# A change to a kernel

A Trainium2 kernel in Tile. Each change is traced through the code before it is run; then its result is given, and at the end why.

## The kernel

This version passes the check below. Parts that the changes do not touch are left out, as marked.

~~~python
import math
from contextlib import ExitStack
from types import SimpleNamespace
import concourse.bass as bass
import concourse.tile as tile
from concourse import mybir
from concourse.bass import ts
from concourse.masks import make_identity
from concourse._compat import with_exitstack
F32 = mybir.dt.float32
BF16 = mybir.dt.bfloat16
AF = mybir.ActivationFunctionType
ALU = mybir.AluOpType
AX = mybir.AxisListType
PSUM = bass.MemoryType.PSUM
P = 128
B, L, D = 64, 64, 256
NT = B * L
CH = 512
NCH = NT // CH
KD = D // P
CB = CH // L
NTT = NT // P
EPS = 1e-8
MAGIC = 12582912.0
def setup(ctx, tc, a):
    nc = tc.nc
    g = SimpleNamespace(nc=nc, tc=tc, a=a)
    const = ctx.enter_context(tc.tile_pool(name="const", bufs=1))
    g.psum = ctx.enter_context(tc.tile_pool(name="psum", bufs=4, space=PSUM))
    g.ident = const.tile([P, P], F32, name="ident")
    make_identity(nc, g.ident)
    g.identb = const.tile([P, P], BF16, name="identb")
    make_identity(nc, g.identb)
    g.xT = const.tile([P, KD, NT], F32, name="xT")
    for k in range(KD):
        nc.sync.dma_start(g.xT[:, k, :], a["xT"][ts(k, P), :])
    g.condT = const.tile([P, KD, B], F32, name="condT")
    nc.sync.dma_start(g.condT, a["condT"].rearrange("(k p) b -> p k b", p=P))
    return g
def bank(g, shape=(P, CH), dt=F32, tag="ps"):
    return g.psum.tile(list(shape), dt, tag=tag, name=tag)
def column(ap):
    return ap.unsqueeze(1)
def softplus(nc, z, t1, t2):
    nc.scalar.activation(t1, z, AF.Abs)
    nc.scalar.activation(t1, t1, AF.Exp, scale=-1.0)
    nc.vector.tensor_scalar(t2, t1, 1.0, None, ALU.add)
    nc.vector.scalar_tensor_tensor(t1, t2, 1.0, t1, ALU.subtract, ALU.subtract)
    nc.scalar.activation(t2, t2, AF.Ln)
    nc.vector.scalar_tensor_tensor(z, z, 0.0, t2, ALU.max, ALU.add)
    nc.vector.tensor_sub(z, z, t1)
def rsqrt(nc, v, r, t):
    nc.scalar.activation(r, v, AF.Sqrt)
    nc.vector.reciprocal(r, r)
    nc.vector.tensor_mul(t, r, r)
    nc.vector.tensor_mul(t, t, v)
    nc.vector.tensor_scalar(t, t, -0.5, 1.5, ALU.mult, ALU.add)
    nc.vector.tensor_mul(r, r, t)
def evict(nc, i, out, in_):
    if i % 2:
        nc.scalar.copy(out, in_)
    else:
        nc.vector.tensor_copy(out, in_)
def scan_weights(g, pool):
    nc, a = g.nc, g.a
    N = a["Ws"].shape[1]
    w = SimpleNamespace(N=N)
    w.Wp = pool.tile([P, KD, 2 * N], F32, name="Wp")
    nc.sync.dma_start(w.Wp, a["Wp"].rearrange("(k p) n -> p k n", p=P))
    w.Ws = pool.tile([P, KD, N], F32, name="Ws")
    nc.sync.dma_start(w.Ws, a["Ws"].rearrange("(k p) n -> p k n", p=P))
    w.conv_b = pool.tile([P, KD], F32, name="conv_b")
    nc.sync.dma_start(w.conv_b, a["conv_b"].rearrange("(k p) -> p k", p=P))
    w.Wo = pool.tile([P, D], F32, name="Wo")
    w.col = pool.tile([P, 5], F32, name="col")
# ... lines 77 to 79 left out
        for i, src in enumerate((a["bp"][0:N], a["bp"][N : 2 * N], a["bs"], a["A_log"], a["dt_log"])):
            nc.sync.dma_start(w.col[r, i : i + 1], column(src))
    w.bo = pool.tile([P, KD], F32, name="bo")
    nc.sync.dma_start(w.bo, a["bo"].rearrange("(k p) -> p k", p=P))
    return w
def conditioned_scan(g, w, keep):
    nc, tc, a = g.nc, g.tc, g.a
    N = w.N
    HB = B // 2
    cs = keep.tile([P, HB, L], F32, name="cs")
    with tc.tile_pool(name="cv", bufs=1) as cvp:
        cv = cvp.tile([P, B, P], F32, name="cv")
        with tc.tile_pool(name="toeplitz", bufs=1) as tp:
            T = tp.tile([P, L, P], F32, name="T")
            xl = tp.tile([P, B, P], F32, name="xl")
# ... lines 95 to 110 left out
        with tc.tile_pool(name="scan", bufs=1) as sp, tc.tile_pool(name="conv", bufs=2) as cp2:
            sB = sp.tile([P, HB, L], F32, name="sB")
            sC = sp.tile([P, HB, L], F32, name="sC")
            sU = sp.tile([P, HB, L], F32, name="sU")
            t1 = sp.tile([P, HB, L], F32, name="t1")
            t2 = sp.tile([P, HB, L], F32, name="t2")
            dec = sp.tile([P, HB, L], F32, name="dec")
            small = sp.tile([P, 4], F32, name="small")
# ... lines 119 to 125 left out
            for c in range(NCH):
                conv = cp2.tile([P, KD, CB, L], F32, name="conv")
# ... lines 128 to 160 left out
def attention_weights(g, pool):
# ... lines 162 to 164 left out
    w.Wq = pool.tile([P, KD, w.H * w.K], F32, name="Wq")
    nc.sync.dma_start(w.Wq, a["WqT"].rearrange("(k p) n -> p k n", p=P))
    w.Wk = pool.tile([P, KD, w.H * w.K], F32, name="Wk")
    nc.sync.dma_start(w.Wk, a["WkT"].rearrange("(k p) n -> p k n", p=P))
    w.Wv = pool.tile([P, KD, w.H * w.V], F32, name="Wv")
    nc.sync.dma_start(w.Wv, a["WvT"].rearrange("(k p) n -> p k n", p=P))
    w.Wout = pool.tile([P, w.H * w.V // P, D], F32, name="Wout")
    nc.sync.dma_start(w.Wout, a["WoutT"].rearrange("(k p) n -> p k n", p=P))
    w.mask = pool.tile([P, 8], F32, name="mask")
# ... lines 174 to 181 left out
def attention(g, ws, wa, cs):
    nc, tc = g.nc, g.tc
    N, H, V = ws.N, wa.H, wa.V
    cs2 = cs.rearrange("p b l -> p (b l)")
    with tc.tile_pool(name="at1", bufs=1) as p1, tc.tile_pool(name="at2", bufs=2) as p2:
        for c in range(NCH):
            r = slice((c // 4) * N, (c // 4 + 1) * N)
            y = p2.tile([P, KD, CH], F32, name="y")
# ... lines 190 to 194 left out
            kT = p2.tile([P, 2, CH], F32, name="kT")
            for hg in range(2):
# ... lines 197 to 199 left out
                q = p1.tile([P, CB, 8, L], F32, name=f"q{hg}")
# ... lines 201 to 211 left out
            oT = p2.tile([P, H // 2, CH], F32, name="oT")
            def scores(pr):
                E = p2.tile([P, H, L], F32, name="E")
                mx = p2.tile([P, H], F32, name="mx")
# ... lines 216 to 228 left out
                z = p2.tile([P, H], F32, name="z")
                nc.vector.tensor_reduce(z, E, AX.X, ALU.add)
                nc.vector.reciprocal(z, z)
                v = p2.tile([P, H, V], F32, name="v")
# ... lines 233 to 241 left out
                return E, v
            def values(pr, E, v):
                for j in range(2):
                    rj = slice(j * L, (j + 1) * L)
                    ps = bank(g, (P, H // 2, L), tag="acc")
                    for h in range(H):
                        nc.tensor.matmul(ps[ts(h % 2, V), h // 2, :], v[rj, h, :], E[rj, h, :], start=True, stop=True)
                    nc.scalar.copy(oT[:, :, ts(pr * 2 + j, L)], ps)
            def project():
                for k in range(KD):
                    ps = bank(g, tag="acc")
                    for i in range(H // 2):
                        nc.tensor.matmul(
                            ps, wa.Wout[:, i, ts(k, P)], oT[:, i, :], start=(i == 0), stop=(i == H // 2 - 1)
                        )
                    xc = g.xT[:, k, ts(c, CH)]
                    nc.vector.tensor_add(xc, xc, ps)
# ... lines 259 to 265 left out
def ffn0_weights(g, pool):
    nc, a = g.nc, g.a
    w = SimpleNamespace()
    w.F = a["ffn0_w1T"].shape[1]
    w.Wc = pool.tile([P, KD, D], F32, name="Wc")
    nc.sync.dma_start(w.Wc, a["cond2_w"].rearrange("(k p) n -> p k n", p=P))
    w.w1 = pool.tile([P, KD, w.F], F32, name="w1")
    nc.sync.dma_start(w.w1, a["ffn0_w1T"].rearrange("(k p) n -> p k n", p=P))
    w.w2 = pool.tile([P, w.F // P, D], F32, name="w2")
    nc.sync.dma_start(w.w2, a["ffn0_w2T"].rearrange("(k p) n -> p k n", p=P))
    w.n1 = pool.tile([P, D], F32, name="n1")
    nc.sync.dma_start(w.n1, a["norm1_w"].partition_broadcast(P))
    w.n2 = pool.tile([P, w.F], F32, name="n2")
    nc.sync.dma_start(w.n2, a["norm2_w"].partition_broadcast(P))
    w.act = pool.tile([P, 2], F32, name="act")
    nc.sync.dma_start(w.act[:, 0:1], a["act_scale"].partition_broadcast(P))
    nc.sync.dma_start(w.act[:, 1:2], a["act_bias"].partition_broadcast(P))
    return w
def ternary(g, pool, w, ones, name):
    nc = g.nc
    n = w.shape[1] * w.shape[2]
    wq = pool.tile([P, w.shape[1], w.shape[2]], BF16, name=f"{name}q")
    s = pool.tile([P, 2], F32, name=f"{name}s")
    nc.vector.tensor_reduce(s[:, 0:1], w, AX.XY, ALU.add, apply_absolute_value=True)
    ps = bank(g)
# ... lines 291 to 297 left out
def ffn0(g, w):
    nc, tc = g.nc, g.tc
    F = w.F
    NF = F // P
    TT = CH // P
    with (
        tc.tile_pool(name="f1", bufs=1) as p1,
        tc.tile_pool(name="f2", bufs=2) as p2,
    ):
        ones = p1.tile([P, P], F32, name="ones")
# ... lines 308 to 310 left out
        ys = p1.tile([P, KD, B], F32, name="ys")
        nc.vector.tensor_scalar(ys, g.condT, 1.0 / math.sqrt(D), None, ALU.mult)
        ysq = p1.tile([P, KD, B], F32, name="ysq")
        nc.vector.tensor_mul(ysq, ys, ys)
        wsq = p1.tile([P, KD, D], F32, name="wsq")
        nc.vector.tensor_mul(wsq, w.Wc, w.Wc)
        ps = bank(g)
        for k in range(KD):
            nc.tensor.matmul(ps[:B, :D], ysq[:, k, :], wsq[:, k, :], start=(k == 0), stop=(k == KD - 1))
        d = p1.tile([B, D], F32, name="d")
        d2 = p1.tile([B, 2, D], F32, name="d2")
        nc.vector.tensor_scalar(d2[:, 0, :], ps[:B, :D], EPS, None, ALU.add)
        rsqrt(nc, d2[:, 0, :], d, d2[:, 1, :])
        def row_stats(x, n):
            ss = p2.tile([P, TT], F32, name=f"ss{n}")
            sq = p2.tile([P, F], F32, name="sq")
            for t in range(TT):
                nc.scalar.activation(sq[:, :n], x[:, t, :], AF.Square, accum_out=ss[:, t : t + 1])
            rs = p2.tile([P, 2, TT], F32, name=f"rs{n}")
            nc.vector.tensor_scalar(ss, ss, 1.0 / n, EPS, ALU.mult, ALU.add)
            rsqrt(nc, ss, rs[:, 0, :], rs[:, 1, :])
            return rs[:, 0, :]
        def quantized(x, rs, wn, mean, n):
            for t in range(TT):
                nc.vector.scalar_tensor_tensor(x[:, t, :], x[:, t, :], rs[:, t : t + 1], wn, ALU.mult, ALU.mult)
            am = p2.tile([P, TT], F32, name=f"am{n}")
            nc.vector.tensor_reduce(am, x, AX.X, ALU.max, apply_absolute_value=True)
            nc.vector.tensor_scalar(am, am, 1e-5, None, ALU.max)
            sc = p2.tile([P, TT], F32, name=f"sc{n}")
            nc.vector.reciprocal(sc, am)
            nc.vector.tensor_scalar(sc, sc, 127.0, None, ALU.mult)
            back = p2.tile([P, TT], F32, name=f"back{n}")
            nc.vector.tensor_scalar(back, am, 1.0 / 127.0, mean, ALU.mult, ALU.mult)
            q = p2.tile([P, TT, n], BF16, name=f"q{n}")
# ... lines 345 to 348 left out
        def front(c, v):
            xs = p2.tile([P, KD, CB, L], F32, name="xs")
# ... lines 351 to 357 left out
            gm = p2.tile([P, TT, D], F32, name="gm")
            for t in range(TT):
# ... lines 360 to 366 left out
                dt = p2.tile([P, D], F32, name="dt")
# ... lines 368 to 378 left out
            qT = p2.tile([P, KD, CH], BF16, name="qT")
            nc.vector.tensor_copy(qT, pt)
            v.h = p2.tile([P, TT, F], F32, name="h")
# ... lines 382 to 392 left out
        def back(c, v):
# ... lines 394 to 396 left out
            for t in range(TT):
# ... lines 398 to 400 left out
                q2T = p2.tile([P, NF, P], BF16, name="q2T")
# ... lines 402 to 405 left out
                o = p2.tile([P, D], F32, name="o")
# ... lines 407 to 413 left out
        now = SimpleNamespace()
        for _ in front(0, now):
            pass
        for c in range(NCH):
# ... lines 418 to 422 left out
            for _ in pieces:
                pass
            now = after
def rnn_weights(g, pool):
    nc, a = g.nc, g.a
    w = SimpleNamespace()
    w.Wx = pool.tile([P, KD, D], F32, name="Wx")
    nc.sync.dma_start(w.Wx, a["rnn_Wx"].rearrange("(k p) n -> p k n", p=P))
    w.Wh = pool.tile([P, KD, D], F32, name="Wh")
    nc.sync.dma_start(w.Wh, a["rnn_Wh"].rearrange("(k p) n -> p k n", p=P))
    w.b = pool.tile([P, KD], F32, name="rb")
    nc.sync.dma_start(w.b, a["rnn_b"].rearrange("(k p) -> p k", p=P))
    return w
def rnn(g, w, hs):
    nc = g.nc
    xv = g.xT.rearrange("p k (b t) -> p k b t", t=L)
    for t in range(L):
        for o in range(KD):
            ps = bank(g, (P, B), tag=("ps", "acc")[o])
            for k in range(KD):
                nc.tensor.matmul(ps, w.Wx[:, k, ts(o, P)], xv[:, k, :, t], start=(k == 0), stop=False)
            for k in range(KD):
                prev = hs[:, k, :, t - 1] if t else g.condT[:, k, :]
                nc.tensor.matmul(ps, w.Wh[:, k, ts(o, P)], prev, start=False, stop=(k == KD - 1))
            nc.scalar.activation(hs[:, o, :, t], ps, AF.Tanh, bias=w.b[:, o : o + 1])
def mamba_weights(g, pool):
    nc, a = g.nc, g.a
    w = SimpleNamespace()
    w.I = a["m_xproj"].shape[0]
    w.S = a["m_A_log"].shape[1]
    w.R = a["m_W_dt"].shape[0]
    w.NI = w.I // P
    w.Win = pool.tile([P, KD, 2 * w.I], F32, name="Win")
    nc.sync.dma_start(w.Win, a["m_W_in"].rearrange("(k p) n -> p k n", p=P))
    w.Wxp = pool.tile([P, w.NI, w.R + 2 * w.S], F32, name="Wxp")
    nc.sync.dma_start(w.Wxp, a["m_xproj"].rearrange("(k p) n -> p k n", p=P))
    w.Wdt = pool.tile([w.R, w.I], F32, name="Wdt")
    nc.sync.dma_start(w.Wdt, a["m_W_dt"])
    w.Wout = pool.tile([P, w.NI, D], F32, name="mWout")
    nc.sync.dma_start(w.Wout, a["m_W_out"].rearrange("(k p) n -> p k n", p=P))
    w.taps = pool.tile([P, w.NI, 4], F32, name="taps")
    nc.sync.dma_start(w.taps, a["m_conv_w"].rearrange("(k p) n -> p k n", p=P))
    w.col = pool.tile([P, 3, w.NI], F32, name="mcol")
    for i, n in enumerate(("m_conv_b", "m_b_dt", "m_D")):
        nc.sync.dma_start(w.col[:, i, :], a[n].rearrange("(k p) -> p k", p=P))
    w.A = pool.tile([P, w.NI, w.S], F32, name="A")
    nc.sync.dma_start(w.A, a["m_A_log"].rearrange("(k p) n -> p k n", p=P))
    return w
def mamba(g, w, hs):
    nc, tc = g.nc, g.tc
    NI, S, R = w.NI, w.S, w.R
    W = R + 2 * S
    nc.scalar.activation(w.A, w.A, AF.Exp)
    nc.vector.tensor_scalar(w.A, w.A, -1.0, None, ALU.mult)
    hs2 = hs.rearrange("p k b t -> p k (b t)")
    seq = lambda t: t.rearrange("p (b l) -> p b l", l=L)
    with tc.tile_pool(name="m1", bufs=1) as p1, tc.tile_pool(name="m2", bufs=2) as p2:
        dAs = [p1.tile([P, NI, CB, L + 1], F32, name=f"dA{i}") for i in range(2)]
        hbs = [p1.tile([P, NI, CB, L + 1], F32, name=f"hb{i}") for i in range(3)]
        for t in (*dAs, *hbs):
            nc.gpsimd.memset(t[:, :, :, 0:1], 0.0)
        def head(c, v):
            tok = ts(c, CH)
            v.xc = p2.tile([P, NI, CH], F32, name="xc")
            v.sz = p2.tile([P, NI, CH], F32, name="sz")
            v.delta = p2.tile([P, NI, CH], F32, name="delta")
            v.dx = p2.tile([P, NI, CH], F32, name="dx")
            v.dbc = p2.tile([W, CH], F32, name="dbc")
            for i in range(NI):
                ps = bank(g)
                for k in range(KD):
                    nc.tensor.matmul(ps, w.Win[:, k, ts(i, P)], hs2[:, k, tok], start=(k == 0), stop=(k == KD - 1))
                acc = v.xc[:, i, :]
                nc.scalar.activation(acc, ps, AF.Identity, bias=w.col[:, 0, i : i + 1], scale=w.taps[:, i, 3:4])
                for s in range(1, 4):
                    to = seq(acc)[:, :, s:]
                    nc.vector.scalar_tensor_tensor(
                        to, seq(ps)[:, :, : L - s], w.taps[:, i, 3 - s : 4 - s], to, ALU.mult, ALU.add
                    )
                yield
            nc.scalar.activation(v.xc, v.xc, AF.Silu)
            for i in range(NI):
                ps = bank(g)
                for k in range(KD):
                    nc.tensor.matmul(ps, w.Win[:, k, ts(NI + i, P)], hs2[:, k, tok], start=(k == 0), stop=(k == KD - 1))
                nc.scalar.activation(v.sz[:, i, :], ps, AF.Silu)
            yield
            ps = bank(g)
            for i in range(NI):
                nc.tensor.matmul(ps[:W, :], w.Wxp[:, i, :], v.xc[:, i, :], start=(i == 0), stop=(i == NI - 1))
            nc.scalar.copy(v.dbc, ps[:W, :])
            yield
            for i in range(NI):
                ps = bank(g)
                nc.tensor.matmul(ps, w.Wdt[:, ts(i, P)], v.dbc[:R, :], start=True, stop=True)
                z = v.delta[:, i, :]
                nc.scalar.activation(z, ps, AF.Identity, bias=w.col[:, 1, i : i + 1])
                softplus(nc, z, p2.tile([P, CH], F32, name="t1"), p2.tile([P, CH], F32, name="t2"))
                nc.vector.tensor_mul(v.dx[:, i, :], z, v.xc[:, i, :])
                yield
        def broadcast(v, n):
            got = []
            for row in (R + n, R + S + n):
                ps = bank(g)
                nc.tensor.matmul(ps, g.ident[:W, row : row + 1].to_broadcast([W, P]), v.dbc, start=True, stop=True)
                got.append(seq(ps).unsqueeze(1).to_broadcast([P, NI, CB, L]))
            return got
        now = SimpleNamespace()
        for _ in head(0, now):
            pass
        bc = broadcast(now, 0)
        for c in range(NCH):
            after = SimpleNamespace()
            pieces = head(c + 1, after) if c + 1 < NCH else iter(())
            yp = [bank(g, tag="acc") for _ in range(NI)]
            for n in range(S):
                dA, hb = dAs[n % 2], hbs[(c * S + n) % 3]
                for i in range(NI):
                    nc.scalar.activation(
                        dA[:, i, :, 1:], seq(now.delta[:, i, :]), AF.Exp, scale=w.A[:, i, n : n + 1]
                    )
                hv = hb[:, :, :, 1:]
                hf = hb.rearrange("p i b l -> p (i b l)")
                nc.vector.tensor_tensor(hv, now.dx.rearrange("p i (b l) -> p i b l", l=L), bc[0], ALU.mult)
                nc.vector.tensor_tensor_scan(hf, dA.rearrange("p i b l -> p (i b l)"), hf, 0.0, ALU.mult, ALU.add)
                nc.vector.tensor_tensor(hv, hv, bc[1], ALU.mult)
                if n + 1 < S:
                    bc = broadcast(now, n + 1)
                for i in range(NI):
                    nc.tensor.matmul(yp[i], g.ident, hb[:, i, :, 1:], start=(n == 0), stop=(n == S - 1))
                next(pieces, None)
            for _ in pieces:
                pass
            if c + 1 < NCH:
                bc = broadcast(after, 0)
            xc = now.xc
            for i in range(NI):
                nc.vector.scalar_tensor_tensor(
                    xc[:, i, :], xc[:, i, :], w.col[:, 2, i : i + 1], yp[i], ALU.mult, ALU.add
                )
                nc.gpsimd.tensor_mul(xc[:, i, :], xc[:, i, :], now.sz[:, i, :])
            for k in range(KD):
                ps = bank(g)
                for i in range(NI):
                    nc.tensor.matmul(ps, w.Wout[:, i, ts(k, P)], xc[:, i, :], start=(i == 0), stop=(i == NI - 1))
                x = g.xT[:, k, ts(c, CH)]
                nc.vector.tensor_add(x, x, ps)
            now = after
NE = 8
def top2(g, pool, sel, rank):
    nc = g.nc
    msk = pool.tile([P, NTT, NE], F32, name="msk")
    one = pool.tile([P, NTT, NE], F32, name="one")
    m = pool.tile([P, NTT], F32, name="m")
    rk = rank.unsqueeze(1).to_broadcast([P, NTT, NE])
    wide = lambda t: t.unsqueeze(2).to_broadcast([P, NTT, NE])
    for i in range(2):
        to = (msk, one)[i]
        nc.vector.tensor_reduce(m, sel, AX.X, ALU.max)
        nc.vector.tensor_tensor(to, sel, wide(m), ALU.is_equal)
        nc.vector.tensor_tensor(to, to, rk, ALU.mult)
        nc.vector.tensor_reduce(m, to, AX.X, ALU.max)
        nc.vector.tensor_tensor(to, to, wide(m), ALU.is_equal)
        if i == 0:
            nc.vector.scalar_tensor_tensor(sel, msk, -3e38, sel, ALU.mult, ALU.add)
    nc.vector.tensor_add(msk, msk, one)
    return msk
def ranks(g, pool):
    rank = pool.tile([P, NE], F32, name="rank")
    for e in range(NE):
        g.nc.gpsimd.memset(rank[:, e : e + 1], float(NE - e))
    return rank
def spread(g, gates, c, e, tag="ps"):
    ps = bank(g, tag=tag)
    for t in range(CH // P):
        col = gates[:, c * (CH // P) + t, e : e + 1]
        g.nc.tensor.matmul(ps[:, ts(t, P)], col.to_broadcast([P, P]), g.ident, start=True, stop=True)
    return ps
def moe_weights(g, pool):
    nc, a = g.nc, g.a
    w = SimpleNamespace()
    w.Wr = pool.tile([P, 2 * KD, NE], F32, name="Wr")
    nc.sync.dma_start(w.Wr, a["moe_WrT"].rearrange("(k p) n -> p k n", p=P))
    w.rb = pool.tile([P, NE], F32, name="rbias")
    nc.sync.dma_start(w.rb, a["moe_rb"].partition_broadcast(P))
    for n in ("s1", "s3", "s2", "r1", "r2"):
        src = a[f"moe_{n}"]
        t = pool.tile([P, src.shape[0] // P, src.shape[1]], F32, name=f"moe_{n}")
        nc.sync.dma_start(t, src.rearrange("(k p) n -> p k n", p=P))
        setattr(w, n, t)
    return w
def moe(g, w, x2T):
    nc, tc = g.nc, g.tc
    with tc.tile_pool(name="e1", bufs=1) as p1, tc.tile_pool(name="e3", bufs=3) as p3:
        rank = ranks(g, p1)
        s = p1.tile([P, NTT, NE], F32, name="s")
        ps = bank(g, (P, NTT, NE))
        for t in range(NTT):
            for k in range(KD):
                nc.tensor.matmul(ps[:, t, :], g.xT[:, k, ts(t, P)], w.Wr[:, k, :], start=(k == 0), stop=False)
            for j in range(2):
                b = 2 * t + j
                for k in range(KD):
                    row = g.condT[:, k, b : b + 1].to_broadcast([P, L])
                    nc.tensor.matmul(ps[ts(j, L), t, :], row, w.Wr[:, KD + k, :], start=False, stop=(k == KD - 1))
        nc.scalar.activation(s, ps, AF.Sigmoid)
        sel = p1.tile([P, NTT, NE], F32, name="sel")
        nc.vector.tensor_tensor(sel, s, w.rb.unsqueeze(1).to_broadcast([P, NTT, NE]), ALU.add)
        msk = top2(g, p1, sel, rank)
        den = p1.tile([P, NTT], F32, name="den")
        big = p1.tile([P, NTT], F32, name="big")
        nc.vector.tensor_mul(s, s, msk)
        nc.vector.tensor_reduce(den, s, AX.X, ALU.add)
        nc.vector.tensor_scalar(big, den, 1e-9, None, ALU.is_gt)
        nc.vector.tensor_scalar(den, den, 1e-9, None, ALU.add)
        nc.vector.reciprocal(den, den)
        nc.vector.tensor_mul(den, den, big)
        nc.vector.tensor_scalar(big, big, -0.5, 0.5, ALU.mult, ALU.add)
        gates = p1.tile([P, NTT, NE], F32, name="gates")
        wide = lambda t: t.unsqueeze(2).to_broadcast([P, NTT, NE])
        nc.vector.tensor_tensor(gates, s, wide(den), ALU.mult)
        nc.vector.tensor_tensor(msk, msk, wide(big), ALU.mult)
        nc.vector.tensor_add(gates, gates, msk)
        NS = w.s1.shape[2] // P
        NR = w.r1.shape[2] // P
        PE_ = NR // NE
        total = NS + NR
        for c in range(NCH):
            x = g.xT[:, :, ts(c, CH)]
            po = [bank(g, tag="acc") for _ in range(KD)]
            def up(i):
                h = p3.tile([P, CH], F32, name="h")
                act = p3.tile([P, CH], F32, name="act")
                ps = bank(g)
                lhs, j = (w.s1, i) if i < NS else (w.r1, i - NS)
                for k in range(KD):
                    nc.tensor.matmul(ps, lhs[:, k, ts(j, P)], x[:, k, :], start=(k == 0), stop=(k == KD - 1))
                if i < NS:
                    nc.scalar.activation(act, ps, AF.Silu)
                    ps = bank(g)
                    for k in range(KD):
                        nc.tensor.matmul(ps, w.s3[:, k, ts(j, P)], x[:, k, :], start=(k == 0), stop=(k == KD - 1))
                    nc.vector.scalar_tensor_tensor(h, ps, 0.5, act, ALU.mult, ALU.mult)
                else:
                    nc.scalar.activation(act, ps, AF.Gelu)
                    if j % PE_ == 0:
                        up.gate = spread(g, gates, c, j // PE_, tag="acc")
                    nc.vector.tensor_mul(h, act, up.gate)
                return h
            def down(i, h):
                lhs, j = (w.s2, i) if i < NS else (w.r2, i - NS)
                for k in range(KD):
                    nc.tensor.matmul(po[k], lhs[:, j, ts(k, P)], h, start=(i == 0), stop=(i == total - 1))
            ahead = None
            for i in range(total):
                h = up(i)
                if ahead is not None:
                    down(i - 1, ahead)
                ahead = h
            down(total - 1, ahead)
            for k in range(KD):
                nc.scalar.mul(x2T[:, k, ts(c, CH)], po[k], 0.25)
def ffn1_expert(g, pool, e, HID):
    nc, a = g.nc, g.a
    w1 = pool.tile([P, KD, HID], F32, name="g_w1")
    nc.sync.dma_start(w1, a["ffn1_W1"][e].rearrange("(k p) n -> p k n", p=P))
    w2 = pool.tile([P, KD, HID], F32, name="g_w2")
    nc.sync.dma_start(w2, a["ffn1_W2"][e].rearrange("(k p) n -> p k n", p=P))
    nfull = HID // P
    rest = HID - nfull * P
    w3 = pool.tile([P, nfull + (rest > 0), D], F32, name="g_w3")
    src = a["ffn1_W3"][e]
    nc.sync.dma_start(w3[:, :nfull, :], src[: nfull * P].rearrange("(k p) n -> p k n", p=P))
    if rest:
        nc.sync.dma_start(w3[:rest, nfull, :], src[nfull * P :])
    return w1, w2, w3
def ffn1(g, wpool, x2T, out):
    nc, tc, a = g.nc, g.tc, g.a
    HID = a["ffn1_W1"].shape[2]
    nb = -(-HID // P)
    with tc.tile_pool(name="g1", bufs=1) as p1, tc.tile_pool(name="g3", bufs=3) as p3:
        Wg = p1.tile([P, KD, NE], F32, name="Wg")
        nc.sync.dma_start(Wg, a["ffn1_WgT"].rearrange("(k p) n -> p k n", p=P))
        rank = ranks(g, p1)
        ps = bank(g, (P, NTT, NE))
        for t in range(NTT):
            for k in range(KD):
                nc.tensor.matmul(ps[:, t, :], x2T[:, k, ts(t, P)], Wg[:, k, :], start=(k == 0), stop=(k == KD - 1))
        wgt = p1.tile([P, NTT, NE], F32, name="wgt")
        sel = p1.tile([P, NTT, NE], F32, name="gsel")
        nc.scalar.copy(wgt, ps)
        nc.vector.tensor_copy(sel, ps)
        msk = top2(g, p1, sel, rank)
        nc.vector.tensor_mul(wgt, wgt, msk)
        for e in range(NE):
            w1, w2, w3 = ffn1_expert(g, wpool, e, HID)
            for c in range(NCH):
                x = x2T[:, :, ts(c, CH)]
                po = [bank(g, tag="acc") for _ in range(KD)]
                we = p3.tile([P, CH], F32, name="we")
                nc.vector.tensor_copy(we, spread(g, wgt, c, e, tag="acc"))
                def up(i):
                    n = min(P, HID - i * P)
                    cols = slice(i * P, i * P + n)
                    s = p3.tile([P, CH], F32, name="gs")
                    h = p3.tile([P, CH], F32, name="gh")
                    ps = bank(g)
                    for k in range(KD):
                        nc.tensor.matmul(ps[:n, :], w1[:, k, cols], x[:, k, :], start=(k == 0), stop=(k == KD - 1))
                    nc.scalar.activation(s[:n, :], ps[:n, :], AF.Silu)
                    ps = bank(g)
                    for k in range(KD):
                        nc.tensor.matmul(ps[:n, :], w2[:, k, cols], x[:, k, :], start=(k == 0), stop=(k == KD - 1))
                    nc.vector.tensor_mul(h[:n, :], s[:n, :], ps[:n, :])
                    return h[:n, :]
                def down(i, h):
                    n = h.shape[0]
                    for k in range(KD):
                        nc.tensor.matmul(po[k], w3[:n, i, ts(k, P)], h, start=(i == 0), stop=(i == nb - 1))
                ahead = None
                for i in range(nb):
                    h = up(i)
                    if ahead is not None:
                        down(i - 1, ahead)
                    ahead = h
                down(nb - 1, ahead)
                for k in range(KD):
                    o = p3.tile([P, CH], F32, name="go")
                    nc.vector.tensor_mul(o, po[k], we)
                    xc = g.xT[:, k, ts(c, CH)]
                    nc.gpsimd.tensor_add(xc, xc, o)
                    if e == NE - 1:
                        nc.sync.dma_start(out[ts(k, P), ts(c, CH)], xc)
def scoped(tc, name, side=None):
    stack = ExitStack()
    kw = {"side": side} if side else {}
    return stack.enter_context(tc.tile_pool(name=name, bufs=1, **kw)), stack.close
@with_exitstack
def tile_adaln_attn_ffn_d2(ctx: ExitStack, tc: tile.TileContext, a: dict, out: bass.AP):
    g = setup(ctx, tc, a)
    p_mamba, close_mamba = scoped(tc, "w_mamba")
    p_mid, close_mid = scoped(tc, "w_mid")
    p_attn, close_attn = scoped(tc, "w_attn")
# ... lines 766 to 768 left out
    w_ffn0 = ffn0_weights(g, p_mid)
    w_rnn = rnn_weights(g, p_mid)
    w_mamba = mamba_weights(g, p_mamba)
    attention(g, w_scan, w_attn, cs)
    close_attn()
    ffn0(g, w_ffn0)
    p_hs, close_hs = scoped(tc, "hs", side="right")
    hs = p_hs.tile([P, KD, B, L], F32, name="hs")
# ... lines 777 to 780 left out
    close_mamba()
    x2 = ctx.enter_context(tc.tile_pool(name="x2", bufs=1))
    x2T = x2.tile([P, KD, NT], F32, name="x2T")
    experts = ctx.enter_context(tc.tile_pool(name="experts", bufs=2))
    p_moe, close_moe = scoped(tc, "w_moe")
    moe(g, moe_weights(g, p_moe), x2T)
    close_moe()
    ffn1(g, experts, x2T, out)
def layout(np, i):
    def T(v):
        return np.swapaxes(v, -1, -2)
    x, cond = i["x"], i["cond_1024"]
    pad = np.zeros((L - 1, D), cond.dtype)
    m = {
        "xT": x.reshape(NT, D).T,
        "x_back": x[:, ::-1].transpose(1, 0, 2),
        "cond_pad": np.concatenate([pad, cond[::-1]]),
        "condT": cond.T,
        "WqT": i["L0_attn_query_proj"].transpose(2, 1, 0).reshape(D, -1),
        "WkT": i["L0_attn_key_proj"].transpose(2, 0, 1).reshape(D, -1),
        "WvT": i["L0_attn_value_proj"].transpose(2, 0, 1).reshape(D, -1),
        "WoutT": i["L0_attn_output_proj"].transpose(1, 2, 0).reshape(-1, D),
        "cond2_w": i["L0_cond2_weight"],
        "ffn0_w1T": i["L0_ffn_w1"].T,
        "ffn0_w2T": i["L0_ffn_w2"].T,
        "norm1_w": i["L0_ffn_norm1_w"],
        "norm2_w": i["L0_ffn_norm2_w"],
        "act_scale": i["L0_ffn_act_scale"],
        "act_bias": i["L0_ffn_act_bias"],
        "rnn_Wx": i["L1_cond_Wx"],
        "rnn_Wh": i["L1_cond_Wh"],
        "rnn_b": i["L1_cond_b"],
        "m_W_in": i["L1_attn_W_in"],
        "m_conv_w": i["L1_attn_W_conv"][:, 0],
        "m_conv_b": i["L1_attn_b_conv"],
        "m_xproj": i["L1_attn_W_xproj"],
        "m_W_dt": i["L1_attn_W_dt"],
        "m_b_dt": i["L1_attn_b_dt"],
        "m_A_log": i["L1_attn_A_log"],
        "m_D": i["L1_attn_D"],
        "m_W_out": i["L1_attn_W_out"],
        "moe_WrT": i["L1_cond2_W_router"].T,
        "moe_rb": i["L1_cond2_router_bias"],
        "moe_s1": i["L1_cond2_s_w1"].transpose(2, 0, 1).reshape(D, -1),
        "moe_s3": i["L1_cond2_s_w3"].transpose(2, 0, 1).reshape(D, -1),
        "moe_s2": T(i["L1_cond2_s_w2"]).reshape(-1, D),
        "moe_r1": i["L1_cond2_r_w1"].transpose(2, 0, 1).reshape(D, -1),
        "moe_r2": T(i["L1_cond2_r_w2"]).reshape(-1, D),
        "ffn1_WgT": i["L1_ffn_Wg"].T,
        "ffn1_W1": T(i["L1_ffn_W1"]),
        "ffn1_W2": T(i["L1_ffn_W2"]),
        "ffn1_W3": T(i["L1_ffn_W3"]),
    }
    for n in ("conv_b", "Wp", "bp", "Ws", "bs", "A_log", "dt_log", "Wo", "bo"):
        m[n] = i[f"L0_cond_{n}"]
    return {n: np.ascontiguousarray(v) for n, v in m.items()}
def kernel(**inputs):
    import numpy as _np
    import concourse.bacc as _bacc
    from concourse.bass_utils import run_bass_kernel_spmd as _run
    nc = _bacc.Bacc("TRN2", target_bir_lowering=False, num_devices=1)
    arrays, aps = {}, {}
    for name, v in layout(_np, inputs).items():
        arrays[f"in_{name}_dram"] = v
        aps[name] = nc.dram_tensor(
            f"in_{name}_dram", v.shape, mybir.dt.from_np(v.dtype), kind="ExternalInput"
        ).ap()
    out = nc.dram_tensor("out_dram", (D, NT), F32, kind="ExternalOutput").ap()
    with tile.TileContext(nc) as tc:
        tile_adaln_attn_ffn_d2(tc, aps, out)
    r = _run(nc, [arrays], core_ids=[0])
    return _np.ascontiguousarray(r.results[0]["out_dram"].T).reshape(B, L, D)
~~~

## The check

Each version is built for the chip and then run in the instruction-level simulator with its race detector on. The run must end, and the outputs must be finite and agree with the reference within bounds. A version can fail by a data race, a semaphore race, a deadlock, NaN or inf, wrong values, a read of memory that it has not written, or a refusal by the build. The simulator fills memory that was never written with NaN and refuses most reads of bytes that still belong to an earlier tile. Tile gives a tile its slot at its first write; tiles of one tag take their slots in the order in which the code first writes them, while other ready work may be reordered; a deadlock over slots is found when the kernel is built.

## Change 1, to the kernel above

~~~diff
--- before.py
+++ after.py
@@ -569,24 +569,120 @@
                 nc.vector.tensor_add(x, x, ps)
             now = after
 NE = 8
-def top2(g, pool, sel, rank):
+TT = CH // P
+TR = 256
+REG = NT
+NTL = (2 * NT + NE * (TR - 1)) // TR
+def top2_masks(g, pool, sel, rank, n):
     nc = g.nc
-    msk = pool.tile([P, NTT, NE], F32, name="msk")
-    one = pool.tile([P, NTT, NE], F32, name="one")
-    m = pool.tile([P, NTT], F32, name="m")
-    rk = rank.unsqueeze(1).to_broadcast([P, NTT, NE])
-    wide = lambda t: t.unsqueeze(2).to_broadcast([P, NTT, NE])
-    for i in range(2):
-        to = (msk, one)[i]
+    first = pool.tile([P, n, NE], F32, name="first")
+    second = pool.tile([P, n, NE], F32, name="second")
+    m = pool.tile([P, n], F32, name="m")
+    rk = rank.unsqueeze(1).to_broadcast([P, n, NE])
+    wide = lambda t: t.unsqueeze(2).to_broadcast([P, n, NE])
+    for i, to in enumerate((first, second)):
         nc.vector.tensor_reduce(m, sel, AX.X, ALU.max)
         nc.vector.tensor_tensor(to, sel, wide(m), ALU.is_equal)
         nc.vector.tensor_tensor(to, to, rk, ALU.mult)
         nc.vector.tensor_reduce(m, to, AX.X, ALU.max)
         nc.vector.tensor_tensor(to, to, wide(m), ALU.is_equal)
         if i == 0:
-            nc.vector.scalar_tensor_tensor(sel, msk, -3e38, sel, ALU.mult, ALU.add)
-    nc.vector.tensor_add(msk, msk, one)
-    return msk
+            nc.vector.scalar_tensor_tensor(sel, first, -3e38, sel, ALU.mult, ALU.add)
+    return first, second
+class Routing:
+    def __init__(self, g, pool, name):
+        nc, tc = g.nc, g.tc
+        self.g, self.pool = g, pool
+        self.x = tc.dram_tile((NE * REG, D), F32, name=f"{name}_x")
+        self.y = tc.dram_tile((NE * REG, D), F32, name=f"{name}_y")
+        self.before = pool.tile([P, P], BF16, name="before")
+        self.ones = pool.tile([P, P], BF16, name="onesb")
+        nc.gpsimd.memset(self.ones, 1.0)
+        nc.gpsimd.affine_select(
+            out=self.before, in_=self.ones, compare_op=ALU.is_gt, fill=0.0, base=0, pattern=[[1, P]], channel_multiplier=-1
+        )
+        self.region = pool.tile([P, NE], F32, name="region")
+        for e in range(NE):
+            nc.gpsimd.memset(self.region[:, e : e + 1], float(e * REG))
+        self.seen = pool.tile([P, NTT + 1, NE], BF16, name="seen")
+        nc.gpsimd.memset(self.seen[:, 0, :], 0.0)
+        self.row = pool.tile([P, NTT, 2], mybir.dt.int32, name="row")
+    def place(self, c, masks, work):
+        nc = self.g.nc
+        t0 = c * TT
+        both = work.tile([P, TT, NE], BF16, name="both")
+        nc.vector.tensor_add(both, *masks)
+        for t in range(TT):
+            nc.vector.tensor_add(self.seen[:, t0 + t + 1, :], self.seen[:, t0 + t, :], both[:, t, :])
+        ps = bank(self.g, (P, TT, NE))
+        nc.tensor.matmul(ps, self.before, both, start=True, stop=False)
+        nc.tensor.matmul(ps, self.ones, self.seen[:, t0 : t0 + TT, :], start=False, stop=True)
+        at = work.tile([P, TT, NE], F32, name="at")
+        nc.vector.tensor_tensor(at, ps, self.region.unsqueeze(1).to_broadcast([P, TT, NE]), ALU.add)
+        for j in range(2):
+            mine = work.tile([P, TT, NE], F32, name="mine")
+            rowf = work.tile([P, TT], F32, name="rowf")
+            nc.vector.tensor_mul(mine, at, masks[j])
+            nc.vector.tensor_reduce(rowf, mine, AX.X, ALU.add)
+            nc.vector.tensor_copy(self.row[:, t0 : t0 + TT, j], rowf)
+    def send(self, c, rows):
+        for t in range(TT):
+            for j in range(2):
+                to = self.row[:, c * TT + t, j : j + 1]
+                self.g.nc.gpsimd.indirect_dma_start(
+                    out=self.x, out_offset=bass.IndirectOffsetOnAxis(ap=to, axis=0), in_=rows[:, t, :], in_offset=None
+                )
+    def fetch(self, c, rows):
+        for t in range(TT):
+            for j in range(2):
+                of = self.row[:, c * TT + t, j : j + 1]
+                self.g.nc.gpsimd.indirect_dma_start(
+                    out=rows[:, t, j, :], out_offset=None, in_=self.y, in_offset=bass.IndirectOffsetOnAxis(ap=of, axis=0)
+                )
+    def tiles(self, work):
+        nc = self.g.nc
+        I32 = mybir.dt.int32
+        ps = bank(self.g, (P, NE))
+        nc.tensor.matmul(ps, self.ones, self.seen[:, NTT, :], start=True, stop=True)
+        n = work.tile([P, NE], F32, name="n_e")
+        nc.vector.tensor_copy(n, ps)
+        nk = REG // TR
+        step = work.tile([P, NE, nk], F32, name="step")
+        nc.gpsimd.iota(step, [[0, NE], [TR, nk]], base=0, channel_multiplier=0, allow_small_or_imprecise_dtypes=True)
+        nc.vector.tensor_tensor(step, n.unsqueeze(2).to_broadcast([P, NE, nk]), step, ALU.is_gt)
+        count = work.tile([P, NE], F32, name="count")
+        nc.vector.tensor_reduce(count, step, AX.X, ALU.add)
+        one = work.tile([P, NE], F32, name="one_e")
+        nc.vector.memset(one, 1.0)
+        end = work.tile([P, NE], F32, name="end")
+        nc.vector.tensor_tensor_scan(end, one, count, 0.0, ALU.mult, ALU.add)
+        begin = work.tile([P, NE], F32, name="begin")
+        nc.vector.tensor_sub(begin, end, count)
+        i = work.tile([P, NTL, NE], F32, name="i")
+        nc.gpsimd.iota(i, [[1, NTL], [0, NE]], base=0, channel_multiplier=0, allow_small_or_imprecise_dtypes=True)
+        e = work.tile([P, NTL, NE], F32, name="e")
+        nc.gpsimd.iota(e, [[0, NTL], [1, NE]], base=0, channel_multiplier=0, allow_small_or_imprecise_dtypes=True)
+        tall = lambda t: t.unsqueeze(1).to_broadcast([P, NTL, NE])
+        inside = work.tile([P, NTL, NE], F32, name="inside")
+        t = work.tile([P, NTL, NE], F32, name="t")
+        nc.vector.tensor_tensor(inside, i, tall(begin), ALU.is_ge)
+        nc.vector.tensor_tensor(t, i, tall(end), ALU.is_lt)
+        nc.vector.tensor_mul(inside, inside, t)
+        nc.vector.tensor_mul(e, e, inside)
+        nc.vector.tensor_tensor(i, i, tall(begin), ALU.subtract)
+        nc.vector.tensor_mul(i, i, inside)
+        nc.vector.tensor_scalar(i, i, float(TR), None, ALU.mult)
+        nc.vector.scalar_tensor_tensor(i, e, float(REG), i, ALU.mult, ALU.add)
+        out = work.tile([P, 2, NTL], I32, name="tiles")
+        both = work.tile([P, 2, NTL], F32, name="tilesf")
+        nc.vector.tensor_reduce(both[:, 0, :], e, AX.X, ALU.add)
+        nc.vector.tensor_reduce(both[:, 1, :], i, AX.X, ALU.add)
+        nc.vector.tensor_copy(out, both)
+        return out
+def top2(g, pool, sel, rank):
+    first, second = top2_masks(g, pool, sel, rank, NTT)
+    g.nc.vector.tensor_add(first, first, second)
+    return first
 def ranks(g, pool):
     rank = pool.tile([P, NE], F32, name="rank")
     for e in range(NE):
@@ -611,7 +707,7 @@
         nc.sync.dma_start(t, src.rearrange("(k p) n -> p k n", p=P))
         setattr(w, n, t)
     return w
-def moe(g, w, x2T):
+def moe(g, w, x2T, ready):
     nc, tc = g.nc, g.tc
     with tc.tile_pool(name="e1", bufs=1) as p1, tc.tile_pool(name="e3", bufs=3) as p3:
         rank = ranks(g, p1)
@@ -682,77 +778,156 @@
             down(total - 1, ahead)
             for k in range(KD):
                 nc.scalar.mul(x2T[:, k, ts(c, CH)], po[k], 0.25)
-def ffn1_expert(g, pool, e, HID):
+            if c:
+                ready(c - 1)
+        ready(NCH - 1)
+class Gate:
+    def __init__(self, g, pool, x2T):
+        nc = g.nc
+        self.g, self.x2T = g, x2T
+        self.Wg = pool.tile([P, KD, NE], F32, name="Wg")
+        nc.sync.dma_start(self.Wg, g.a["ffn1_WgT"].rearrange("(k p) n -> p k n", p=P))
+        self.rank = ranks(g, pool)
+        self.weight = pool.tile([P, NTT, 2], F32, name="weight")
+        self.routing = Routing(g, pool, "ffn1")
+    def chunk(self, c, work):
+        nc, g, x2T = self.g.nc, self.g, self.x2T
+        ps = bank(g, (P, TT, NE))
+        for t in range(TT):
+            for k in range(KD):
+                nc.tensor.matmul(
+                    ps[:, t, :], x2T[:, k, ts(c * TT + t, P)], self.Wg[:, k, :], start=(k == 0), stop=(k == KD - 1)
+                )
+        rows = work.tile([P, TT, D], F32, name="rows")
+        for half in range(2):
+            pt = bank(g, (P, 2, D))
+            for t in range(2):
+                for k in range(KD):
+                    nc.tensor.transpose(pt[:, t, ts(k, P)], x2T[:, k, ts(c * TT + half * 2 + t, P)], g.ident)
+            nc.scalar.copy(rows[:, ts(half, 2), :], pt)
+        score = work.tile([P, TT, NE], F32, name="score")
+        sel = work.tile([P, TT, NE], F32, name="gsel")
+        nc.vector.tensor_copy(score, ps)
+        nc.vector.tensor_copy(sel, score)
+        masks = top2_masks(g, work, sel, self.rank, TT)
+        for j in range(2):
+            mine = work.tile([P, TT, NE], F32, name="mine")
+            nc.vector.tensor_mul(mine, score, masks[j])
+            nc.vector.tensor_reduce(self.weight[:, ts(c, TT), j], mine, AX.X, ALU.add)
+        self.routing.place(c, masks, work)
+        self.routing.send(c, rows)
+def in_order(tc, ap, engines, most):
+    ins, values = tc.nc.values_load_multi_w_load_instructions(
+        ap,
+        engines=engines,
+        min_val=0,
+        max_val=most,
+        skip_runtime_bounds_check_because="the table's entries are made from counts and lie in these bounds",
+    )
+    for i in ins:
+        tc.keep_in_program_order(i)
+    return values[0]
+def ffn1_weights(g, pool, e):
     nc, a = g.nc, g.a
-    w1 = pool.tile([P, KD, HID], F32, name="g_w1")
-    nc.sync.dma_start(w1, a["ffn1_W1"][e].rearrange("(k p) n -> p k n", p=P))
-    w2 = pool.tile([P, KD, HID], F32, name="g_w2")
-    nc.sync.dma_start(w2, a["ffn1_W2"][e].rearrange("(k p) n -> p k n", p=P))
-    nfull = HID // P
-    rest = HID - nfull * P
-    w3 = pool.tile([P, nfull + (rest > 0), D], F32, name="g_w3")
-    src = a["ffn1_W3"][e]
-    nc.sync.dma_start(w3[:, :nfull, :], src[: nfull * P].rearrange("(k p) n -> p k n", p=P))
-    if rest:
-        nc.sync.dma_start(w3[:rest, nfull, :], src[nfull * P :])
-    return w1, w2, w3
-def ffn1(g, wpool, x2T, out):
+    HID = a["ffn1_W1"].shape[2]
+    full = HID // P
+    w12 = pool.tile([P, KD, 2 * HID], F32, name="w12")
+    F, R = full * P, HID - full * P
+    for i, n in enumerate(("ffn1_W1", "ffn1_W2")):
+        src = a[n][bass.ds(e, 1)].rearrange("o (k p) n -> p (o k) n", p=P)
+        nc.sync.dma_start(w12[:, :, i * F : (i + 1) * F], src[:, :, :F])
+        nc.sync.dma_start(w12[:, :, 2 * F + i * R : 2 * F + (i + 1) * R], src[:, :, F:])
+    w3 = pool.tile([P, full + 1, D], F32, name="w3")
+    src = a["ffn1_W3"][bass.ds(e, 1)]
+    nc.sync.dma_start(w3[:, :full, :], src[:, : full * P].rearrange("o (k p) n -> p (o k) n", p=P))
+    nc.sync.dma_start(w3[P // 2 :, full, :], src[:, full * P :].rearrange("o p n -> p (o n)"))
+    return w12, w3
+def ffn1(g, gate, out):
     nc, tc, a = g.nc, g.tc, g.a
     HID = a["ffn1_W1"].shape[2]
-    nb = -(-HID // P)
-    with tc.tile_pool(name="g1", bufs=1) as p1, tc.tile_pool(name="g3", bufs=3) as p3:
-        Wg = p1.tile([P, KD, NE], F32, name="Wg")
-        nc.sync.dma_start(Wg, a["ffn1_WgT"].rearrange("(k p) n -> p k n", p=P))
-        rank = ranks(g, p1)
-        ps = bank(g, (P, NTT, NE))
-        for t in range(NTT):
+    full = HID // P
+    H2 = P // 2
+    assert HID - full * P == H2
+    S = TR // P
+    routing = gate.routing
+    with (
+        tc.tile_pool(name="g1", bufs=1) as p1,
+        tc.tile_pool(name="gw", bufs=3) as pw,
+        tc.tile_pool(name="g2", bufs=2) as p2,
+        tc.tile_pool(name="g3", bufs=3) as p3,
+    ):
+        table = routing.tiles(p1)
+        def load(i):
+            v = SimpleNamespace()
+            SP, POOL = mybir.EngineType.SP, mybir.EngineType.Pool
+            e = in_order(tc, table[0:1, 0, i : i + 1], [SP], NE - 1)
+            v.row = in_order(tc, table[0:1, 1, i : i + 1], [SP, POOL], NE * REG - TR)
+            v.w12, v.w3 = ffn1_weights(g, pw, e)
+            v.x = pw.tile([P, S, D], F32, name="gx")
+            nc.sync.dma_start(v.x, routing.x[bass.ds(v.row, TR), :].rearrange("(s p) d -> p s d", p=P))
+            return v
+        def turn(v):
+            ps = bank(g, (P, KD, TR))
+            for s in range(S):
+                for k in range(KD):
+                    nc.tensor.transpose(ps[:, k, ts(s, P)], v.x[:, s, ts(k, P)], g.ident)
+            v.xT = p2.tile([P, KD, TR], F32, name="gxT")
+            nc.vector.tensor_copy(v.xT, ps)
+        def up(v):
+            v.h = p2.tile([P, full + 1, TR], F32, name="gh")
+            for i in range(full + 1):
+                ps = bank(g, (P, 2, TR))
+                if i < full:
+                    for j in range(2):
+                        for k in range(KD):
+                            nc.tensor.matmul(
+                                ps[:, j, :], v.w12[:, k, ts(j * full + i, P)], v.xT[:, k, :], start=(k == 0), stop=(k == KD - 1)
+                            )
+                    s = p3.tile([P, TR], F32, name="gs")
+                    nc.scalar.activation(s, ps[:, 0, :], AF.Silu)
+                    nc.vector.tensor_mul(v.h[:, i, :], s, ps[:, 1, :])
+                else:
+                    for k in range(KD):
+                        nc.tensor.matmul(
+                            ps[:, 0, :], v.w12[:, k, 2 * full * P :], v.xT[:, k, :], start=(k == 0), stop=(k == KD - 1)
+                        )
+                    s = p3.tile([P, TR], F32, name="gs")
+                    nc.scalar.activation(s[H2:, :], ps[:H2, 0, :], AF.Silu)
+                    nc.vector.tensor_mul(v.h[H2:, i, :], s[H2:, :], ps[H2:, 0, :])
+        def down(v):
+            po = bank(g, (P, S, D), tag="acc")
+            for s in range(S):
+                for i in range(full + 1):
+                    r = slice(0, P) if i < full else slice(H2, P)
+                    nc.tensor.matmul(po[:, s, :], v.h[r, i, ts(s, P)], v.w3[r, i, :], start=(i == 0), stop=(i == full))
+            y = p2.tile([P, S, D], F32, name="gy")
+            nc.scalar.copy(y, po)
+            nc.gpsimd.dma_start(routing.y[bass.ds(v.row, TR), :].rearrange("(s p) d -> p s d", p=P), y)
+        now = load(0)
+        turn(now)
+        after = load(1)
+        for i in range(NTL):
+            up(now)
+            if i + 1 < NTL:
+                turn(after)
+            nxt = load(i + 2) if i + 2 < NTL else None
+            down(now)
+            now, after = after, nxt
+        for c in range(NCH):
+            rows = p2.tile([P, TT, 2, D], F32, name="rows2")
+            routing.fetch(c, rows)
+            po = [bank(g, tag="acc") for _ in range(KD)]
+            for t in range(TT):
+                o = p3.tile([P, D], F32, name="go")
+                wt = gate.weight[:, c * TT + t, :]
+                nc.vector.tensor_scalar(o, rows[:, t, 0, :], wt[:, 0:1], None, ALU.mult)
+                nc.vector.scalar_tensor_tensor(o, rows[:, t, 1, :], wt[:, 1:2], o, ALU.mult, ALU.add)
+                for k in range(KD):
+                    nc.tensor.transpose(po[k][:, ts(t, P)], o[:, ts(k, P)], g.ident)
             for k in range(KD):
-                nc.tensor.matmul(ps[:, t, :], x2T[:, k, ts(t, P)], Wg[:, k, :], start=(k == 0), stop=(k == KD - 1))
-        wgt = p1.tile([P, NTT, NE], F32, name="wgt")
-        sel = p1.tile([P, NTT, NE], F32, name="gsel")
-        nc.scalar.copy(wgt, ps)
-        nc.vector.tensor_copy(sel, ps)
-        msk = top2(g, p1, sel, rank)
-        nc.vector.tensor_mul(wgt, wgt, msk)
-        for e in range(NE):
-            w1, w2, w3 = ffn1_expert(g, wpool, e, HID)
-            for c in range(NCH):
-                x = x2T[:, :, ts(c, CH)]
-                po = [bank(g, tag="acc") for _ in range(KD)]
-                we = p3.tile([P, CH], F32, name="we")
-                nc.vector.tensor_copy(we, spread(g, wgt, c, e, tag="acc"))
-                def up(i):
-                    n = min(P, HID - i * P)
-                    cols = slice(i * P, i * P + n)
-                    s = p3.tile([P, CH], F32, name="gs")
-                    h = p3.tile([P, CH], F32, name="gh")
-                    ps = bank(g)
-                    for k in range(KD):
-                        nc.tensor.matmul(ps[:n, :], w1[:, k, cols], x[:, k, :], start=(k == 0), stop=(k == KD - 1))
-                    nc.scalar.activation(s[:n, :], ps[:n, :], AF.Silu)
-                    ps = bank(g)
-                    for k in range(KD):
-                        nc.tensor.matmul(ps[:n, :], w2[:, k, cols], x[:, k, :], start=(k == 0), stop=(k == KD - 1))
-                    nc.vector.tensor_mul(h[:n, :], s[:n, :], ps[:n, :])
-                    return h[:n, :]
-                def down(i, h):
-                    n = h.shape[0]
-                    for k in range(KD):
-                        nc.tensor.matmul(po[k], w3[:n, i, ts(k, P)], h, start=(i == 0), stop=(i == nb - 1))
-                ahead = None
-                for i in range(nb):
-                    h = up(i)
-                    if ahead is not None:
-                        down(i - 1, ahead)
-                    ahead = h
-                down(nb - 1, ahead)
-                for k in range(KD):
-                    o = p3.tile([P, CH], F32, name="go")
-                    nc.vector.tensor_mul(o, po[k], we)
-                    xc = g.xT[:, k, ts(c, CH)]
-                    nc.gpsimd.tensor_add(xc, xc, o)
-                    if e == NE - 1:
-                        nc.sync.dma_start(out[ts(k, P), ts(c, CH)], xc)
+                xc = g.xT[:, k, ts(c, CH)]
+                nc.vector.tensor_add(xc, xc, po[k])
+                nc.sync.dma_start(out[ts(k, P), ts(c, CH)], xc)
 def scoped(tc, name, side=None):
     stack = ExitStack()
     kw = {"side": side} if side else {}
@@ -781,11 +956,13 @@
     close_mamba()
     x2 = ctx.enter_context(tc.tile_pool(name="x2", bufs=1))
     x2T = x2.tile([P, KD, NT], F32, name="x2T")
-    experts = ctx.enter_context(tc.tile_pool(name="experts", bufs=2))
+    routed = ctx.enter_context(tc.tile_pool(name="routed", bufs=1))
+    gate = Gate(g, routed, x2T)
     p_moe, close_moe = scoped(tc, "w_moe")
-    moe(g, moe_weights(g, p_moe), x2T)
+    with tc.tile_pool(name="gate2", bufs=2) as work:
+        moe(g, moe_weights(g, p_moe), x2T, lambda c: gate.chunk(c, work))
     close_moe()
-    ffn1(g, experts, x2T, out)
+    ffn1(g, gate, out)
 def layout(np, i):
     def T(v):
         return np.swapaxes(v, -1, -2)
~~~

### Trace

1. Hunks in order.
- Hunk 1: `top2_masks` returns `first`, `second`. `Routing` adds DRAM tiles `self.x` and `self.y` of (NE·REG, D) = (32768, 256), SBUF `before`, `onesb`, `region`, `seen`, `row`, and methods `place`, `send`, `fetch`, `tiles`, using PSUM tag "ps". TT=4, TR=256, REG=4096, NTL=(8192+2040)//256=39.
- Hunk 2: `moe` gains `ready`.
- Hunk 3: `ready(c-1)` calls; `Gate` (router matmuls, transposes into `rows`, `place`, `send`); `in_order` register loads; `ffn1_weights` at a register index; new `ffn1` with pools g1, gw (bufs 3), g2, g3 and tags "ps", "acc".
- Hunk 4: pool `experts` goes; `routed` and `gate2` arrive. The three lines before `close_mamba()` are left out.

2. Masks. For `moe`, `top2` returns `first + second`, the old `msk`. In `Gate.chunk`, `sel` is a copy of `score` and only `sel` takes the -3e38. `weight[:, ts(c,TT), j]` is the raw score of choice j, matching the old `wgt * msk`. Equivalent.

3. PSUM slots in `Gate.chunk`. `ps` (128 bytes) stays live until `tensor_copy(score, ps)`; two `pt` tiles of (P,2,256) F32 take 2 KiB each. Three live tiles of tag "ps" fit four slots, and the readers `nc.scalar.copy(rows..., pt)` and `tensor_copy(score, ps)` need no later slot. `ps[:, t, :]` groups run one after the other: `start=True` at t=1 clears bits but keeps t=0's finished data, as the Trainium skill's page "PSUM — Partial Sum Buffer" states. No deadlock over slots arises here.

4. `place`. `seen[:, 0, :]` is memset, and `seen[t0+t+1] = seen[t0+t] + both[t]`; values are at most 32, exact in BF16. `before` is 1 where column − partition > 0, so `before.T @ both` counts earlier partitions of the same token tile, and `ones.T @ seen[t0:t0+TT]` adds all earlier tiles. Both matmuls cover the same 32 columns, `start=True` then `start=False`. Example: c=0, t=0, token 0 picks expert 3, so its row is 3·4096+0 = 12288. Every (token, expert) pair gets its own row, so indices inside one scatter are unique, and the largest is 7·4096+4095 = 32767, in bounds.

5. Who writes `routing.x`? The only writer is `send`: `indirect_dma_start(out=self.x, out_offset=..., in_=rows[:, t, :])`. It writes 32·2·128 = 8192 rows in all; for expert e these are rows e·4096 to e·4096+n_e−1. No memset or other DMA touches `self.x` after `tc.dram_tile`.

6. The table. `count[e]` = number of k with n_e > 256k = ceil(n_e/256). `end` is the running sum, `begin = end − count`. For i inside expert e the row is e·4096 + (i−begin)·256; for i ≥ `end[7]`, `inside` is 0 and both entries are 0. The sum of counts is at most 39 = NTL, so no tile is lost.

7. Does `load` read only written rows? `nc.sync.dma_start(v.x, routing.x[bass.ds(v.row, TR), :]...)` always takes 256 rows. Take n_0 = 1000 as an illustration: count 4; i=0 reads rows 0–255, i=1 rows 256–511, both written; i=3 reads 768–1023, of which 1000–1023 were never written. The same happens at the last tile of every expert whose n_e is no multiple of 256. The n_e depend on data and sum to 8192; all eight being multiples of 256 is very unlikely. Padding trips up to i=38 reread rows 0–255 of expert 0, written when n_0 ≥ 256. So never-written DRAM bytes, NaN-filled in the simulator, are read into `v.x`, on every schedule.

8. Where the NaN goes. In `turn`, `nc.tensor.transpose(ps[:, k, ts(s, P)], v.x[:, s, ts(k, P)], g.ident)` takes the NaN partitions as a TensorE input; they become NaN columns of `v.xT`. In `up` the tokens are columns of the moving operand, so `ps`, `s` and `v.h` hold NaN in those columns. In `down`, `v.h[r, i, ts(s,P)]` is stationary, tokens become output partitions, and `y` has NaN in rows 1000–1023, stored to `routing.y`. `fetch` gathers only `self.row` indices, all below e·4096+n_e. If the transpose only moves data, the output stays finite and the NaN lives on the way. If it is evaluated as a product with the identity, as the Trainium skill's page "TensorE: Matmul & The Clock Gate" writes it, NaN·0 spreads over the 128 tokens of that block and reaches real rows and `out`. Either way NaN passes through engine operands.

9. Repeated writes of `routing.y`. Padding tiles rewrite rows 0–255 with the values tile 0 gave. All `down` stores are written before the `fetch` loop, on the same tracked DRAM tile, from which Tile draws its waits. The Trainium skill's page "DMA: Bandwidth & Descriptors" warns that one queue does not order two DMAs, so the order rests on those waits; whether register-held and indirect offsets are tracked over the whole tile is not printed. A race is possible, not shown.

10. Half tile. `assert HID - full * P == H2` depends on an unprinted shape. `w12[:, k, 2*full*P:]` has 128 columns: W1's rest gives partitions 0–63, W2's rest 64–127. `activation(s[H2:, :], ps[:H2, 0, :], AF.Silu)` moves from start partition 0 to 64; the Trainium skill does not say ScalarE refuses this. `tensor_mul(v.h[H2:, i, :], s[H2:, :], ps[H2:, 0, :])` has one PSUM input and equal starts. `down` reads `v.h[64:128, full]` and `w3[64:128, full]`, both written; `v.h[:64, full]` is never read. In `po` the last matmul, at row 64, follows full-height ones into the same bank from another row position; a bank complaint is possible, unproven.

11. Pipeline slots. Tags `w12`, `w3`, `gx` have three slots for `now`, `after`, `nxt`: `load(2)` fills slot 2; `load(3)` at i=1 reuses tile 0's slot after `down` of tile 0, written at i=0. `gxT`, `gh`, `gy` have two slots and at most two live tiles. In the last loop two `po` tiles of "acc" are live among four slots, each filled by eight... corrected: four transposes of 128 columns per bank, 512 columns, all written before `tensor_add(xc, xc, po[k])`.

12. Build. SBUF totals depend on HID and the MoE weight shapes and cannot be formed; `gate2` adds 8 KiB for `rows` plus small tiles while MoE weights are live. The 78 table loads hold registers on SP and Pool; their allocation is builder behaviour, as is opening `gate2` after `p_moe` and closing it first, which nests properly. No printed operand is illegal: GpSimd touches only SBUF and DRAM, and `y` is copied out of PSUM before its DMA.

13. Weighing. A refusal at build time would come first but no printed line forces it; the races of steps 9 and 10 are only possible. The read of unwritten tail rows of `routing.x` in `load` is certain for ordinary routing counts. The simulator fills never-written memory with NaN, so the fault should surface as NaN in `v.x` entering `turn`'s transpose. A report as an unwritten read is the second guess, and a pass needs the NaN rows to be carried unremarked. Forecast: failure by NaN.

Verdict before the run: it produces NaN or inf (chance of passing: 22 in 100).

### Result

The version produced NaN or inf.

~~~text
NonfiniteError: ffn1_x_8895 has 15104 nan elements, 23.046875%
~~~

## Trying a fix

Step 7 found it: ffn1_x_8895 is `self.x`. 15104 is 23.046875% of 65536, the 256 by 256 block that `load` reads, so 59 rows of D = 256 were never scattered. All rows of `self.x` need finite values before `send`.

~~~diff
--- before.py
+++ after.py
@@ -596,4 +596,8 @@
         self.x = tc.dram_tile((NE * REG, D), F32, name=f"{name}_x")
         self.y = tc.dram_tile((NE * REG, D), F32, name=f"{name}_y")
+        zero = pool.tile([P, TT, D], F32, name="zero")
+        nc.gpsimd.memset(zero, 0.0)
+        for i in range(NE * REG // CH):
+            nc.sync.dma_start(self.x[ts(i, CH), :].rearrange("(s p) d -> p s d", p=P), zero)
         self.before = pool.tile([P, P], BF16, name="before")
         self.ones = pool.tile([P, P], BF16, name="onesb")
~~~

64 stores of 512 rows cover all 32768 rows, and each `send` writes the same DRAM tile later, so Tile should make it wait. Unused rows then give zeros through `up` and `down`. New risks are 4 KiB per partition in `routed` and the order of fill and scatter. A further fault behind the first, in the half tile or in `fetch`, weighs more. Chance of passing: 80 in 100.

The patched version passed the check.

The pass confirms that the fill removes the report and that `self.y` needs none in this check; the patched version was not run on a chip. It cures the fault. It costs 64 more stores and 4 KiB per partition in `routed`, and each `send` has to come after the stores of the rows that it writes. "All rows of `self.x` need finite values" is too wide: only unscattered rows inside windows that `load` reads do, though the build cannot know which.

## Why change 1 failed

The deciding rule is the check's own: DRAM that nothing wrote holds NaN in the simulator, and the check reports it on the DRAM tile itself, over the 65536 elements that one `load` reads. The dense kernel was protected because `ffn1` read `x2T`, which `moe` writes in full, and had no DRAM tile between.

On a chip the tail rows would hold whatever bytes lay there before, and `fetch` gathers only routed rows. Harm needs the transpose to mix tokens; the Trainium skill's page "TensorE: Matmul & The Clock Gate" writes it as a product with the identity, and no run here settles how NaN behaves there, so harm stays unsettled.

The trace in hindsight. Steps 5 and 7 decided it. Step 13 misplaced the report, "NaN in `v.x` entering `turn`'s transpose": the message names the DRAM tile. Step 1 says "three lines before `close_mamba()`" are left out; four are. Step 8's question of spreading through the transpose was not answered, and its closing claim, "Either way NaN passes through engine operands", is not what the run reported. Step 7's n_0 = 1000 was an illustration; steps 10 and 12 rested on unprinted shapes and builder behaviour. The build accepted the kernel, settling step 12 and the assert. The possible race of step 9 and the possible bank complaint of step 10, which step 13 calls a race, stand in lines that the patched version leaves as they were, and its run reported neither.

To carry over. When a change scatters a data-dependent number of rows into a fresh DRAM tile and reads it back in fixed-size windows, check who writes every row of every window, the rows past each count and the windows of padding trips included.
